# Rescheduling of the first-norm variance chain and the weight-splitting work across ScalarE, VectorE and GpSimd in the token-tile loop

A Trainium2 kernel in raw Bass, reviewed for correctness before it was run.

## The reference

~~~python
import numpy as np
import jax
import jax.numpy as jnp
def _softmax(x, axis=-1):
    return jax.nn.softmax(x, axis=axis)
def _gelu(x):
    return jax.nn.gelu(x, approximate=True)
def _silu(x):
    return jax.nn.silu(x)
def _sigmoid(x):
    return jax.nn.sigmoid(x)
def _layernorm(x, axis=-1, eps=1e-05):
    m = jnp.mean(x, axis=axis, keepdims=True)
    v = jnp.var(x, axis=axis, keepdims=True)
    return (x - m) / jnp.sqrt(v + eps)
def _scatter_add(tgt, idx, src, axis=0):
    return tgt.at[idx].add(src)
def _segment_sum(src, seg, n):
    return jax.ops.segment_sum(src, seg, n)
kernel_name = 'mk_seq_preln_d1_jaxref_r4_bd7513'
def setup_inputs(seed: int=0):
    np.random.seed(seed)
    _w = jnp.asarray
    def _L0_attn_setup():
        import jax, jax.numpy as jnp
        import numpy as np
        D_MODEL = 256
        N_HEADS = 16
        DH = D_MODEL // N_HEADS
        B, T = (4, 512)
        ROPE_BASE = 10000.0
        EPS = 1e-06
        def _rope(q, k, base=ROPE_BASE):
            half = q.shape[-1] // 2
            freqs = jnp.arange(half, dtype=q.dtype)
            inv_freq = base ** (-freqs / half)
            pos = jnp.arange(q.shape[2], dtype=q.dtype)
            ang = pos[:, None] * inv_freq[None, :]
            c = jnp.cos(ang)[None, None]
            s = jnp.sin(ang)[None, None]
            def rot(x):
                x1 = x[..., :half]
                x2 = x[..., half:2 * half]
                return jnp.concatenate([x1 * c - x2 * s, x1 * s + x2 * c], axis=-1)
            return (rot(q), rot(k))
        def _phi(x):
            return jax.nn.elu(x) + 1.0
        def _forward(x, Wq, Wk, Wv, Wo):
            Bx, Tx, D = x.shape
            H, dh = (N_HEADS, D // N_HEADS)
            q = (x @ Wq.T).reshape(Bx, Tx, H, dh).transpose(0, 2, 1, 3)
            k = (x @ Wk.T).reshape(Bx, Tx, H, dh).transpose(0, 2, 1, 3)
            v = (x @ Wv.T).reshape(Bx, Tx, H, dh).transpose(0, 2, 1, 3)
            q, k = _rope(q, k)
            q = _phi(q)
            k = _phi(k)
            qT = q.transpose(2, 0, 1, 3)
            kT = k.transpose(2, 0, 1, 3)
            vT = v.transpose(2, 0, 1, 3)
            def step(carry, qkv):
                K_sum, KV = carry
                q_t, k_t, v_t = qkv
                K_sum = K_sum + k_t
                KV = KV + k_t[..., :, None] * v_t[..., None, :]
                num = jnp.einsum('bhd,bhde->bhe', q_t, KV)
                den = jnp.maximum(jnp.einsum('bhd,bhd->bh', q_t, K_sum), EPS)
                return ((K_sum, KV), num / den[..., None])
            init = (jnp.zeros((Bx, H, dh), x.dtype), jnp.zeros((Bx, H, dh, dh), x.dtype))
            _, Y = jax.lax.scan(step, init, (qT, kT, vT))
            Y = Y.transpose(1, 0, 2, 3).reshape(Bx, Tx, D)
            return Y @ Wo.T
        key = jax.random.key(seed)
        kx, kq, kk, kv, ko = jax.random.split(key, 5)
        scale = 0.02
        return {'x': jax.random.normal(kx, (B, T, D_MODEL), jnp.float32), 'Wq': jax.random.normal(kq, (D_MODEL, D_MODEL), jnp.float32) * scale, 'Wk': jax.random.normal(kk, (D_MODEL, D_MODEL), jnp.float32) * scale, 'Wv': jax.random.normal(kv, (D_MODEL, D_MODEL), jnp.float32) * scale, 'Wo': jax.random.normal(ko, (D_MODEL, D_MODEL), jnp.float32) * scale}
    _L0_attn_in = _L0_attn_setup()
    def _L0_ffn_setup():
        import jax, jax.numpy as jnp
        import numpy as np
        DIM = 256
        HIDDEN = 512
        N_EXPERTS = 8
        TOP_K = 2
        EPS = 1e-06
        def rms_norm(x, scale, eps=EPS):
            ms = jnp.mean(jnp.square(x.astype(jnp.float32)), axis=-1, keepdims=True)
            s = scale.astype(jnp.float32) * jax.lax.rsqrt(ms + eps)
            return x * s.astype(x.dtype)
        def moe_linear(xf, ids, W):
            E = W.shape[0]
            out = jnp.zeros((xf.shape[0], W.shape[1]), dtype=xf.dtype)
            for e in range(E):
                out = out + jnp.where((ids == e)[:, None], xf @ W[e].T, 0.0)
            return out
        key = jax.random.key(seed)
        k1, k2, k3, k4 = jax.random.split(key, 4)
        x = jax.random.normal(k1, (4, 1024, DIM), dtype=jnp.float32)
        norm_scale = jnp.ones((DIM,), dtype=jnp.float32)
        w_router = jax.random.normal(k2, (N_EXPERTS, DIM), dtype=jnp.float32) / np.sqrt(DIM)
        lim_up = np.sqrt(6.0 / (DIM + 2 * HIDDEN))
        w_up = jax.random.uniform(k3, (N_EXPERTS, 2 * HIDDEN, DIM), dtype=jnp.float32, minval=-lim_up, maxval=lim_up)
        lim_dn = np.sqrt(6.0 / (HIDDEN + DIM))
        w_down = jax.random.uniform(k4, (N_EXPERTS, DIM, HIDDEN), dtype=jnp.float32, minval=-lim_dn, maxval=lim_dn)
        return {'x': x, 'norm_scale': norm_scale, 'w_router': w_router, 'w_up': w_up, 'w_down': w_down}
    _L0_ffn_in = _L0_ffn_setup()
    _d = {'L0_attn_x': _L0_attn_in['x'], 'L0_attn_Wq': _L0_attn_in['Wq'], 'L0_attn_Wk': _L0_attn_in['Wk'], 'L0_attn_Wv': _L0_attn_in['Wv'], 'L0_attn_Wo': _L0_attn_in['Wo'], 'L0_ffn_norm_scale': _L0_ffn_in['norm_scale'], 'L0_ffn_w_router': _L0_ffn_in['w_router'], 'L0_ffn_w_up': _L0_ffn_in['w_up'], 'L0_ffn_w_down': _L0_ffn_in['w_down']}
    _x0 = _d['L0_attn_x']
    _d['L0_attn_x'] = jax.random.normal(jax.random.fold_in(jax.random.key(seed), 1), (2, 2048, 256), dtype=_x0.dtype)
    del _x0
    return _d
def reference(L0_attn_x, L0_attn_Wq, L0_attn_Wk, L0_attn_Wv, L0_attn_Wo, L0_ffn_norm_scale, L0_ffn_w_router, L0_ffn_w_up, L0_ffn_w_down):
    def _L0_attn_ref(x, Wq, Wk, Wv, Wo):
        import jax, jax.numpy as jnp
        import numpy as np
        D_MODEL = 256
        N_HEADS = 16
        DH = D_MODEL // N_HEADS
        B, T = (4, 512)
        ROPE_BASE = 10000.0
        EPS = 1e-06
        def _rope(q, k, base=ROPE_BASE):
            half = q.shape[-1] // 2
            freqs = jnp.arange(half, dtype=q.dtype)
            inv_freq = base ** (-freqs / half)
            pos = jnp.arange(q.shape[2], dtype=q.dtype)
            ang = pos[:, None] * inv_freq[None, :]
            c = jnp.cos(ang)[None, None]
            s = jnp.sin(ang)[None, None]
            def rot(x):
                x1 = x[..., :half]
                x2 = x[..., half:2 * half]
                return jnp.concatenate([x1 * c - x2 * s, x1 * s + x2 * c], axis=-1)
            return (rot(q), rot(k))
        def _phi(x):
            return jax.nn.elu(x) + 1.0
        def _forward(x, Wq, Wk, Wv, Wo):
            Bx, Tx, D = x.shape
            H, dh = (N_HEADS, D // N_HEADS)
            q = (x @ Wq.T).reshape(Bx, Tx, H, dh).transpose(0, 2, 1, 3)
            k = (x @ Wk.T).reshape(Bx, Tx, H, dh).transpose(0, 2, 1, 3)
            v = (x @ Wv.T).reshape(Bx, Tx, H, dh).transpose(0, 2, 1, 3)
            q, k = _rope(q, k)
            q = _phi(q)
            k = _phi(k)
            qT = q.transpose(2, 0, 1, 3)
            kT = k.transpose(2, 0, 1, 3)
            vT = v.transpose(2, 0, 1, 3)
            def step(carry, qkv):
                K_sum, KV = carry
                q_t, k_t, v_t = qkv
                K_sum = K_sum + k_t
                KV = KV + k_t[..., :, None] * v_t[..., None, :]
                num = jnp.einsum('bhd,bhde->bhe', q_t, KV)
                den = jnp.maximum(jnp.einsum('bhd,bhd->bh', q_t, K_sum), EPS)
                return ((K_sum, KV), num / den[..., None])
            init = (jnp.zeros((Bx, H, dh), x.dtype), jnp.zeros((Bx, H, dh, dh), x.dtype))
            _, Y = jax.lax.scan(step, init, (qT, kT, vT))
            Y = Y.transpose(1, 0, 2, 3).reshape(Bx, Tx, D)
            return Y @ Wo.T
        return _forward(x, Wq, Wk, Wv, Wo)
    def _L0_ffn_ref(x, norm_scale, w_router, w_up, w_down):
        import jax, jax.numpy as jnp
        import numpy as np
        DIM = 256
        HIDDEN = 512
        N_EXPERTS = 8
        TOP_K = 2
        EPS = 1e-06
        def rms_norm(x, scale, eps=EPS):
            ms = jnp.mean(jnp.square(x.astype(jnp.float32)), axis=-1, keepdims=True)
            s = scale.astype(jnp.float32) * jax.lax.rsqrt(ms + eps)
            return x * s.astype(x.dtype)
        def moe_linear(xf, ids, W):
            E = W.shape[0]
            out = jnp.zeros((xf.shape[0], W.shape[1]), dtype=xf.dtype)
            for e in range(E):
                out = out + jnp.where((ids == e)[:, None], xf @ W[e].T, 0.0)
            return out
        B, S, D = x.shape
        skip = x
        xn = rms_norm(x, norm_scale)
        scores = (xn @ w_router.T).astype(jnp.float32)
        scores_topk, idx = jax.lax.top_k(scores, TOP_K)
        weights = jax.nn.softmax(scores_topk, axis=-1)
        xf = jnp.broadcast_to(xn[..., None, :], (B, S, TOP_K, D)).reshape(-1, D)
        ids = idx.reshape(-1)
        up = moe_linear(xf, ids, w_up)
        u, gate = jnp.split(up, 2, axis=-1)
        h = u * jax.nn.silu(gate)
        down = moe_linear(h, ids, w_down)
        down = down.reshape(B, S, TOP_K, D)
        out = jnp.sum(down * weights[..., None].astype(down.dtype), axis=-2)
        return out + skip
    x = L0_attn_x
    x = x + _L0_attn_ref(_layernorm(x, axis=-1), L0_attn_Wq, L0_attn_Wk, L0_attn_Wv, L0_attn_Wo)
    x = x + _L0_ffn_ref(_layernorm(x, axis=-1), L0_ffn_norm_scale, L0_ffn_w_router, L0_ffn_w_up, L0_ffn_w_down)
    return x
_drawn_inputs = setup_inputs
def setup_inputs(seed=0):
    import zlib
    import numpy as np
    out = dict(_drawn_inputs(seed))
    spreads = {'L0_ffn_norm_scale': (1.0, 0.2)}
    factors = {'L0_attn_Wq': 8.0, 'L0_attn_Wk': 8.0, 'L0_attn_Wv': 7.105, 'L0_attn_Wo': 7.157}
    for name, (base, spread) in spreads.items():
        noise = np.random.default_rng([zlib.crc32(name.encode()), seed]).standard_normal(out[name].shape)
        drawn = base * np.exp(spread * noise) if base else spread * noise
        out[name] = jnp.asarray(drawn.astype(out[name].dtype))
    for name, factor in factors.items():
        out[name] = (out[name] * factor).astype(out[name].dtype)
    return out
~~~

## The kernel before

This version passed the check below.

Parts that the change does not touch are left out, as marked.

~~~python
from contextlib import ExitStack
import concourse.bass as bass
from concourse import mybir
P = 128
ALU = mybir.AluOpType
ACT = mybir.ActivationFunctionType
F32 = mybir.dt.float32
BF16 = mybir.dt.bfloat16
F16 = mybir.dt.float16
U32 = mybir.dt.uint32
AX_X = mybir.AxisListType.X
LN_EPS, RMS_EPS, DEN_EPS = 1e-5, 1e-6, 1e-6
HEAD_DIM = 16
ROW = 260
TOKEN, W_SECOND, W_GAP, FIRST_EXPERT = 256, 257, 258, 259
RING = 4
PIECE = 512
RANGE = 2.0 ** 15
LOW_SHIFT = 2.0 ** 12
SQUARES_FLOOR = 1e-12
EXPONENT_BITS = 0x7F800000
def sizes(batches, length, dim, experts, hidden):
    tokens = batches * length
    tiles = tokens // P
    region = tokens + P
    routed = (2 * tokens + experts * (P - 1)) // P
    return tokens, tiles, region, routed
def block_kernel(nc, x, w_qk, w_v, w_o, rope, norm_scale, w_router, w_up, w_down, consts_f, consts_b,
                 token_ids, routed_rows, out, batches, length, experts, hidden):
    dim = x.shape[1]
    tokens, tiles, region, routed_tiles = sizes(batches, length, dim, experts, hidden)
    per_batch = tiles // batches
    heads = dim // HEAD_DIM
    KC = dim // P
    HC = hidden // P
    pad_region = experts * region
    assert batches == 2 and KC == 2 and heads == 16 and tiles % RING == 0 and HC == 4
    assert experts == 8 and hidden == 512
    x_out = out[0:tokens, :]
    with ExitStack() as ctx:
        def sb(name, shape, dt=F32):
            return ctx.enter_context(nc.sbuf_tensor(name, shape, dt))
        def psum(name, shape):
            return ctx.enter_context(nc.psum_tensor(name, shape, F32))
        def sem(name):
            return ctx.enter_context(nc.semaphore(name))
# ... lines 47 to 73 left out
        NF = consts_f.shape[1]
# ... lines 75 to 97 left out
        ones_b = cb[:, P:2 * P]
        ids = sb("ids", [P, tiles + 1], U32)
        xin = sb("xin", [P, RING, dim])
        stats1 = sb("stats1", [P, 2, 6])
# ... lines 102 to 280 left out
        def alive(n):
            return not isinstance(n, int) or 0 <= n < tiles
        def over_tiles(eng, step):
            for n in range(-3, 3 * RING):
                step(n, n % RING)
            with eng.Fori(3, tiles // RING - 1) as group:
                for u in range(RING):
                    step(group * RING + u, u)
            for n in range(tiles - RING, tiles + 4):
                step(n, n % RING)
        ps_gate, ps_up = [bank[0], bank[1]], [bank[2], bank[3]]
        ps_xrT, ps_hidT, ps_down = bank[4], bank[5], [bank[6], bank[7]]
        def piece_of(n, k):
            return (n - 3 * RING) * 2 + k
        assert 2 * (tiles - 4 * RING) == up_pieces and down_pieces == 16
        def down_pieces_of(n):
            if not isinstance(n, int) or n < tiles - RING:
                return [], []
            k = n - (tiles - RING)
            return ([2 * k], [2 * k + 1]) if k < RING else ([], [RING + k])
        down_pieces_last = range(3 * RING, down_pieces)
        def alive2(t):
            return not isinstance(t, int) or 0 <= t < routed_tiles
        def over_routed(eng, step):
            body = 2 * RING
# ... lines 306 to 317 left out
        def later(n, k=1):
            return not isinstance(n, int) or n >= k
        def store_pads(eng, some):
            eng.wait_ge(pads_ready, 1)
# ... lines 322 to 325 left out
        def _(sp):
            def x_rows(n, u):
                return bass.ds((u % 2) * length + (n // 2 if isinstance(n, int) else n_half(n, u)) * P, P)
            def n_half(n, u):
                return (n - (u % 2)) // 2
# ... lines 331 to 341 left out
            def step(n, u):
                m, um = n - 1, (u + 3) % RING
                if alive(m):
                    if not isinstance(m, int) or m + RING < tiles:
                        sp.wait_ge(x1_ready, m + 1)
                        load_x(m + RING, um)
# ... lines 348 to 353 left out
            for u in range(RING):
                sp.wait_ge(scattered[u], 32 * (tiles // RING))
            def load_rows(t, u):
                if not (isinstance(t, int) and t < RING):
                    sp.wait_ge(w_step, 3 * (t - RING + 1))
                start = sp.value_load(start_u[0:1, t:t + 1] if isinstance(t, int) else start_u[0:1, bass.ds(t, 1)],
                                      min_val=0, max_val=pad_region)
                sp.dma_start(xr[:, u, :], routed_rows[bass.ds(start, P), :]).then_inc(rows_loaded[u], 16)
# ... lines 362 to 370 left out
        def _(act):
# ... lines 372 to 395 left out
            def down_squares(e):
                act.wait_ge(down_in[e], 16)
                act.wait_ge(squares_ready, 2 * e + 1)
                nc.scalar.activation(unused[:, 0:2 * PIECE],
                                     down_sb[:, 2 + e * 2:4 + e * 2, :].rearrange("p j n -> p (j n)"),
                                     ACT.Square, accum_out=squares[:, 1, e:e + 1]).then_inc(squares_ready, 1)
            def split_high(p):
                act.wait_ge(low_ready, p + 1)
                nc.scalar.activation(up_sb[:, bass.ds(p, 1), :].rearrange("p j n -> p (j n)").bitcast(F16)[:, 0:PIECE],
                                     up_sb[:, bass.ds(p + 2, 1), :].rearrange("p j n -> p (j n)"),
                                     ACT.Copy, scale=w_scale[:, 0:1]).then_inc(high_ready, 1)
            def split_down_high(p):
                act.wait_ge(down_low_ready, p + 1)
                high = down_sb[:, p, :].bitcast(F16)[:, 0:PIECE]
                nc.scalar.activation(high, down_sb[:, p + 2, :], ACT.Copy,
                                     scale=w_scale[:, 1:2]).then_inc(down_high_ready, 1)
                act.wait_ge(down_high_ready, p + 1)
                nc.scalar.activation(down_small[:, p, :], high, ACT.Copy, scale=1 / LOW_SHIFT).then_inc(down_small_ready, 1)
            def step(n, u):
                nb = (u + 1) % 2
                m, x = n + 1, n + 2
                early, late = down_pieces_of(n)
                if isinstance(n, int) and 0 <= n < experts:
                    if n == 0:
                        load_up(0)
                        load_down(0)
                    else:
                        up_squares(n - 1)
                    if n < experts - 1:
                        load_up(n + 1)
                        load_down(n + 1)
                if not isinstance(n, int):
                    split_high(piece_of(n, 0))
                for p in early:
                    split_down_high(p)
                if alive(n):
                    act.wait_ge(qT_psum, n + 1)
                    if later(n):
                        act.wait_ge(num_psum, n)
                    for j in range(8):
                        nc.scalar.activation(q_head[:, j, :, :],
                                             ps_qT[:, 0:dim].rearrange("p (c t) -> p c t", c=KC),
                                             ACT.Copy, scale=head_mask[:, j:j + 1]).then_inc(q_head_ready, 1)
                    nc.scalar.activation(qT[:, :, :], ps_qT[:, 0:dim], ACT.Copy).then_inc(qT_ready, 1)
                if alive(m):
                    act.wait_ge(v_psum, m + 1)
                    if later(m, 2):
                        act.wait_ge(state_psum, m - 1)
                    nc.scalar.activation(
                        v_pad[:, nb, :, :].rearrange("p (a b) (c d) -> p a (b c) d", b=2, c=2)[:, :, 0:4:3, :],
                        ps_xv[:, dim:2 * dim], ACT.Copy).then_inc(v_ready, 1)
                if alive(n - 3):
                    act.wait_ge(gap_ready, n - 2)
                    if later(n - 3):
                        act.wait_ge(meta_ready, 3 * (n - 3))
                    nc.scalar.activation(egap[:, :], gap[:, :], ACT.Exp).then_inc(egap_ready, 1)
                    act.wait_ge(egap_ready, 2 * (n - 3) + 1)
                    nc.scalar.activation(gap1[:, :], egap[:, :], ACT.Copy, bias=1.0).then_inc(egap_ready, 1)
                if alive(n):
                    act.wait_ge(scores_psum, 4 * n + 2)
                    nc.scalar.activation(attn[:, 1, :, :], ps_scores[1][:, :], ACT.Copy).then_inc(attn_copied, 1)
                if alive(m):
                    act.wait_ge(rot_ready, m + 1)
                    if later(m):
                        act.wait_ge(phi_ready, m)
                    nc.scalar.activation(erot[:, :], rot[:, :], ACT.Exp).then_inc(exp_ready, 1)
                    nc.scalar.activation(rot1[:, :], rot[:, :], ACT.Copy, bias=1.0).then_inc(exp_ready, 1)
                if alive(n - 2):
                    act.wait_ge(xnT_psum, n - 1)
                    if later(n - 2):
                        act.wait_ge(logits_psum, n - 2)
                    nc.scalar.activation(xnT[:, :, :], ps_xv[:, 0:dim], ACT.Copy).then_inc(xnT_ready, 1)
                if alive(x):
                    act.wait_ge(xhatT_psum, x + 1)
                    if later(x, 2):
                        act.wait_ge(v_psum, x - 1)
                    nc.scalar.activation(xhatT[:, u % 2, :, :], ps_qT[:, dim:2 * dim], ACT.Copy).then_inc(xhatT_ready, 1)
                if not isinstance(n, int):
                    split_high(piece_of(n, 1))
                for p in late:
                    split_down_high(p)
                if isinstance(n, int) and 0 < n < experts:
                    down_squares(n - 1)
                if isinstance(n, int) and n == experts - 1:
                    up_squares(n)
                    down_squares(n)
                if alive(n):
                    act.wait_ge(num_psum, n + 1)
                    if later(n):
                        act.wait_ge(wo_psum, n)
                    nc.scalar.activation(yT[:, :, :], ps_num[:, 0:dim], ACT.Copy).then_inc(yT_ready, 1)
                if alive(m):
                    act.wait_ge(kT_psum, m + 1)
                    nc.scalar.activation(kT[:, :, :], ps_xv[:, dim:2 * dim], ACT.Copy).then_inc(kT_ready, 1)
            over_tiles(act, step)
            store_pads(act, range(experts // 2, experts))
            for p in down_pieces_last:
                split_down_high(p)
            def step2(t, u):
                b = u % 2
                if alive2(t + 1):
                    act.wait_ge(xrT_psum, t + 2)
                    nc.scalar.activation(xT_high[:, 1 - b, :, :], ps_xrT[:, 0:dim], ACT.Copy,
                                         scale=x_scale[:, :]).then_inc(xT_high_ready, 1)
                if alive2(t - 1):
                    act.wait_ge(hidT_psum, t)
                    nc.scalar.activation(hT_high, ps_hidT[:, :], ACT.Copy, scale=1 / LOW_SHIFT).then_inc(hT_high_ready, 1)
                if alive2(t):
                    act.wait_ge(gate_psum, t + 1)
                    if not (isinstance(t, int) and t < 1):
                        act.wait_ge(hid_ready, t)
                    nc.scalar.activation(sgate, ps_gate[b][:, :], ACT.Silu,
# ... lines 508 to 510 left out
        def _(dve):
            nc.vector.memset(v_pad[:, :, :, :], 0.0).then_inc(init_done, 1)
            nc.vector.memset(pad_rows[:, :], 0.0).then_inc(table_step, 1)
            def weights_here():
# ... lines 515 to 517 left out
                nc.vector.tensor_copy(pad_rows[:, TOKEN:TOKEN + 1].bitcast(U32),
                                      ids[:, tiles:tiles + 1]).then_inc(table_step, 1)
            def stats_first(n, u):
                dve.wait_ge(x_loaded[u], 4 * (n - u) + 16)
                if later(n, 2):
                    dve.wait_ge(mv1_ready, n - 1)
                nc.vector.bn_stats(stats1[:, u % 2, :], xin[:, u, :]).then_inc(stats1_ready, 1)
            def moments_first(n, u):
# ... lines 526 to 530 left out
                nc.vector.bn_aggr(mv1[:, b, :], stats1[:, b, :]).then_inc(mv1_ready, 1)
            def variance_first(n, u):
                b = u % 2
                dve.wait_ge(mv1_ready, n + 1)
# ... lines 535 to 552 left out
            def rope_table(n, u):
                i = n // 2 if isinstance(n, int) else (n - u % 2) // 2
                return rope_sb[:, bass.ds(i, 1), :].rearrange("p i n -> p (i n)")
            def rotate_cos(n, u):
# ... lines 557 to 626 left out
            def expert_input(n, u):
                dve.wait_ge(xhat2_ready, n + 1)
                dve.wait_ge(rms2_ready, n + 1)
                if not first_round(n):
                    dve.wait_ge(scattered[u], 8 * (n - u))
                nc.vector.scalar_tensor_tensor(rows[:, u, 0:dim], xhat2[:, :], rms2[:, :], scale_sb[:, :],
                                               ALU.mult, ALU.mult).then_inc(xn_ready, 1)
            def copy_logits(n):
                dve.wait_ge(logits_psum, n + 1)
                nc.vector.tensor_copy(scores8[:, :], ps_small[:, 256:256 + experts]).then_inc(route_step, 1)
# ... lines 637 to 702 left out
            def take_scales():
# ... lines 704 to 713 left out
                done(nc.vector.tensor_tensor(up_scale[:, :], w_scale[:, 0:1], x_scale[:, :], ALU.mult))
                done(nc.vector.reciprocal(unscale[:, :], up_scale[:, :]))
                done(nc.vector.tensor_tensor(hid_power[:, 0:1], powers[:, 0:1], powers[:, 2:3], ALU.mult))
                done(nc.vector.tensor_tensor(hid_power[:, 1:2], hid_power[:, 0:1], hid_power[:, 0:1], ALU.mult))
                done(nc.vector.scalar_tensor_tensor(hid_scale[:, :], hid_power[:, 1:2], RANGE * LOW_SHIFT, unscale[:, :],
                                                    ALU.mult, ALU.mult))
                done(nc.vector.scalar_tensor_tensor(down_scale[:, :], hid_power[:, 1:2], RANGE, w_scale[:, 1:2],
                                                    ALU.mult, ALU.mult))
                nc.vector.reciprocal(y_unscale[:, :], down_scale[:, :]).then_inc(low_ready, 2)
                dve.wait_ge(low_ready, 2)
                nc.vector.tensor_copy(scale_peak[:, :], y_unscale[:, :]).then_inc(down_low_ready, 2)
            def split_down_low(p):
                dve.wait_ge(down_high_ready, p + 1)
                parts = down_sb[:, p, :].bitcast(F16)
                nc.vector.scalar_tensor_tensor(parts[:, PIECE:2 * PIECE], down_sb[:, p + 2, :], w_scale[:, 1:2],
                                               parts[:, 0:PIECE], ALU.mult, ALU.subtract).then_inc(down_low_ready, 1)
            def split_low(p):
                dve.wait_ge(high_ready, p + 1)
                parts = up_sb[:, bass.ds(p, 1), :].rearrange("p j n -> p (j n)").bitcast(F16)
                nc.vector.scalar_tensor_tensor(parts[:, PIECE:2 * PIECE],
                                               up_sb[:, bass.ds(p + 2, 1), :].rearrange("p j n -> p (j n)"),
                                               w_scale[:, 0:1], parts[:, 0:PIECE], ALU.mult,
                                               ALU.subtract).then_inc(low_ready, 1)
            def step(n, u):
                m, a, r = n + 1, n - 1, n - 3
                um, ua, ur = (u + 1) % RING, (u + 3) % RING, (u + 1) % RING
                if isinstance(n, int) and n == -1:
                    weights_here()
                if isinstance(n, int) and n == experts:
                    sums_of_squares()
                if isinstance(n, int) and n == experts + 3:
                    take_scales()
                if alive(m):
                    rotate_cos(m, um)
                if alive(r):
                    copy_logits(r)
                if alive(m):
                    rotate_sin(m, um, 0)
                if alive(r):
                    top_values(r)
                if alive(m):
                    rotate_sin(m, um, 1)
                if alive(r):
                    top_gap(r)
                    top_experts(r, ur)
                if alive(a):
                    residual(a, ua)
                if alive(r):
                    one_hots(r, ur)
                if alive(a):
                    stats_second(a)
                if alive(r):
                    member_rows(r, ur)
                if alive(n):
                    mask(n, 0)
                if alive(a):
                    moments_second(a)
                if alive(n + 2):
                    norm1(n + 2, (u + 2) % RING)
                if alive(a):
                    variances_second(a)
                if not isinstance(n, int):
                    split_low(piece_of(n, 0))
                for p in down_pieces_of(n)[0]:
                    split_down_low(p)
                if alive(n):
                    mask(n, 2)
                    mask(n, 3)
                if alive(r):
                    rank_products(r, ur)
                    first_weight(r)
                if isinstance(n, int) and n == experts + 1:
                    bound_norms()
                if alive(m):
                    features(m, um)
                if alive(r):
                    rank_sums(r)
                    second_weight(r, ur)
                if alive(a):
                    norm2(a)
                if alive(r):
                    weight_gap(r, ur)
                if alive(n):
                    state_part(n, u)
                if alive(a):
                    expert_input(a, ua)
                if alive(m):
                    key_products(m, um)
                if alive(r):
                    places(r, ur)
                if alive(m):
                    key_sums(m)
                if alive(n + 3):
                    stats_first(n + 3, (u + 3) % RING)
                if alive(m):
                    denominators(m)
                if alive(n + 3):
                    moments_first(n + 3, (u + 3) % RING)
                if not isinstance(n, int):
                    split_low(piece_of(n, 1))
                for p in down_pieces_of(n)[1]:
                    split_down_low(p)
                if alive(n + 3):
                    variance_first(n + 3, (u + 3) % RING)
            over_tiles(dve, step)
            done = [2]
            def link(ins):
                done[0] += 1
                ins.then_inc(table_step, 1)
                dve.wait_ge(table_step, done[0])
            NT = routed_tiles
            dve.wait_ge(counts_psum, 1)
            link(nc.vector.tensor_copy(counts[:, :], ps_small[:, 272:272 + experts]))
            nc.vector.tensor_tensor(pad_u[:, :], region_start, counts[:, :], ALU.add).then_inc(pads_ready, 1)
            link(nc.vector.tensor_tensor(cmp_c[:, :, :], counts[:, :].unsqueeze(2).to_broadcast([P, experts, 32]),
                                         tile_starts.unsqueeze(1).to_broadcast([P, experts, 32]), ALU.is_gt))
            link(nc.vector.tensor_reduce(ntiles[:, :], cmp_c[:, :, :], AX_X, ALU.add))
            link(nc.vector.tensor_tensor(cum_prod[:, :, :], low_tri.rearrange("p (e f) -> p e f", e=experts),
                                         ntiles[:, :].unsqueeze(1).to_broadcast([P, experts, experts]), ALU.mult))
            link(nc.vector.tensor_reduce(cum[:, :], cum_prod[:, :, :], AX_X, ALU.add))
            link(nc.vector.tensor_tensor(past[:, :, :], tile_iota.unsqueeze(2).to_broadcast([P, NT, experts]),
                                         cum[:, :].unsqueeze(1).to_broadcast([P, NT, experts]), ALU.is_ge))
            link(nc.vector.tensor_reduce(expert_f[:, :], past[:, :, :], AX_X, ALU.add))
            link(nc.vector.tensor_tensor(past_n[:, :, :], past[:, :, :],
                                         ntiles[:, :].unsqueeze(1).to_broadcast([P, NT, experts]), ALU.mult))
            link(nc.vector.tensor_reduce(first_f[:, :], past_n[:, :, :], AX_X, ALU.add))
            link(nc.vector.tensor_tensor(start_f[:, :], tile_iota, first_f[:, :], ALU.subtract))
            link(nc.vector.tensor_scalar(start_f[:, :], start_f[:, :], float(P), None, ALU.mult))
            link(nc.vector.scalar_tensor_tensor(start_f[:, :], expert_f[:, :], float(region), start_f[:, :],
                                                ALU.mult, ALU.add))
            link(nc.vector.tensor_scalar(start_u[:, :], start_f[:, :], float(pad_region), None, ALU.min))
            link(nc.vector.tensor_scalar(expert_f[:, :], expert_f[:, :], float(experts - 1), None, ALU.min))
            nc.vector.tensor_copy(expert_u[:, :], expert_f[:, :]).then_inc(table_ready, 1)
            for p in down_pieces_last:
                split_down_low(p)
            def rows_low(t, u):
                b = u % 2
# ... lines 851 to 854 left out
            def hidden_product(t, u):
                b = u % 2
                dve.wait_ge(up_psum, t + 1)
                dve.wait_ge(sgate_ready, t + 1)
                if not (isinstance(t, int) and t < 2):
                    dve.wait_ge(hidT_psum, t - 1)
                nc.vector.scalar_tensor_tensor(hid[:, b, :], ps_up[b][:, :], hid_scale[:, :], sgate, ALU.mult,
# ... lines 862 to 867 left out
            def row_weights(t, u):
                dve.wait_ge(rows_loaded[u], 4 * (t - u) + 16)
                if not (isinstance(t, int) and t < RING):
                    dve.wait_ge(added, 16 * (t - RING + 1))
                e_t = expert_f[:, t:t + 1] if isinstance(t, int) else expert_f[:, bass.ds(t, 1)]
                nc.vector.tensor_tensor(is_first[:, :], xr[:, u, FIRST_EXPERT:FIRST_EXPERT + 1], e_t,
                                        ALU.is_equal).then_inc(w_step, 1)
# ... lines 875 to 897 left out
        def _(pool):
# ... lines 899 to 904 left out
            pool.dma_start(out[tokens:tokens + P, :], pad_rows[:, 0:dim]).then_inc(spare_zeroed, 16)
            def rstd_first(n, u):
                b = u % 2
                pool.wait_ge(var1_ready, n + 1)
# ... lines 909 to 951 left out
            def accumulate(n, u):
                pool.wait_ge(xhat2_ready, n + 1)
                if not first_round(n):
                    pool.wait_ge(acc_stored[u], 4 * (n - u))
                nc.gpsimd.tensor_tensor(acc[:, u, :], x1[:, :], xhat2[:, :], ALU.add).then_inc(acc_ready, 1)
            def token_column(n, u):
                if not first_round(n):
                    pool.wait_ge(scattered[u], 8 * (n - u))
                nc.gpsimd.tensor_copy(rows[:, u, TOKEN:TOKEN + 1].bitcast(U32),
                                      ids[:, n:n + 1] if isinstance(n, int) else ids[:, bass.ds(n, 1)]).then_inc(tok_ready, 1)
            def member_sum(n, u):
                b = u % 2
# ... lines 964 to 973 left out
                pool.wait_ge(tok_ready, n + 1)
                settle(pool)
                for k in range(2):
                    pool.indirect_dma_start(out=routed_rows[:, :],
                                            out_offset=bass.IndirectOffsetOnAxis(ap=slot_of[:, b, k:k + 1], axis=0),
                                            in_=rows[:, u, :], in_offset=None).then_inc(scattered[u], 16)
            def step(n, u):
                m, um, ua, ur = n + 1, (u + 1) % RING, (u + 3) % RING, (u + 1) % RING
                behind = isinstance(n, int) and n >= tiles
                if isinstance(n, int) and n == 0:
                    pool.wait_ge(weights_in, 16 * 8)
                if isinstance(n, int) and n == experts + 2:
                    pool.wait_ge(norms_ready, 2)
                    nc.gpsimd.tensor_tensor(inv_norms[:, :], norms2[:, :], minus_half.to_broadcast([P, 3]),
                                            ALU.pow).then_inc(inv_norms_ready, 1)
                if alive(m):
                    rotated(m, um)
                if alive(n - 4) and not behind:
                    scatter(n - 4, u)
                if alive(n):
                    mask(n, u)
                if alive(n - 3) and behind:
                    member_sum(n - 3, ur)
                if alive(n - 1):
                    roots_second(n - 1)
                    token_column(n - 1, ua)
                    accumulate(n - 1, ua)
                if alive(n):
                    state_sum(n, u)
                if alive(m):
                    scale_q(m, um)
                    key_sum(m, um)
                if alive(n + 3):
                    rstd_first(n + 3, (u + 3) % RING)
                if alive(n - 3) and not behind:
                    member_sum(n - 3, ur)
                if alive(n - 4) and behind:
                    scatter(n - 4, u)
            over_tiles(pool, step)
            for u in range(RING):
                pool.wait_ge(acc_stored[u], 16 * (tiles // RING))
            pool.wait_ge(spare_zeroed, 16)
            def step2(t, u):
                if not alive2(t - 1):
                    return
                t, u = t - 1, (u + 3) % RING
                pool.wait_ge(y_ready, t + 1)
                if not (isinstance(t, int) and t < 1):
                    pool.wait_ge(added, 16 * t)
                settle(pool)
                pool.indirect_dma_start(
                    out=out[:, :], out_offset=bass.IndirectOffsetOnAxis(ap=token_of[:, u, :], axis=0),
                    in_=y[:, u, :], in_offset=None, compute_op=ALU.add).then_inc(added, 16)
            over_routed(pool, step2)
            pool.wait_ge(added, 16 * routed_tiles)
        @block.tensor
        def _(pe):
            pe.wait_ge(consts_in, 16)
            pe.wait_ge(init_done, 4)
            def transposes(dst, src, chunks):
                for c in range(chunks):
                    last = nc.tensor.transpose(dst[:, c * P:(c + 1) * P], src[:, c * P:(c + 1) * P], ident)
                return last
            def product(dst, lhs, rhs, chunks):
                for c in range(chunks):
                    last = nc.tensor.matmul(dst, lhs(c), rhs(c), start=c == 0, stop=c == chunks - 1)
# ... lines 1040 to 1077 left out
            def attend(n, u):
# ... lines 1079 to 1083 left out
                for c in range(KC):
                    nc.tensor.matmul(ps_num[:, c * P:(c + 1) * P], state[:, b, c, :], qT[:, c, :],
                                     start=c == 0, stop=False, skip_group_check=True)
                for c in range(KC):
                    if c == 1:
                        pe.wait_ge(attn_dve, 3 * n + 3)
                        pe.wait_ge(attn_pool, n + 1)
                    for par in range(2):
                        for g in range(4):
                            last = nc.tensor.matmul(ps_num[32 * g:32 * g + 32, c * P:(c + 1) * P],
                                                    v_pad[:, b, 8 * c + 2 * g + par, :],
                                                    attn[:, 2 * (g // 2) + c, 2 * (g % 2) + par, :],
                                                    start=False, stop=c == KC - 1 and par == 1, skip_group_check=True)
                last.then_inc(num_psum, 1)
            def key_prefix(n, u):
# ... lines 1099 to 1106 left out
                k = phi[:, b, dim:2 * dim]
                nc.tensor.matmul(ps_small[:, 0:dim], causal, k, start=True, stop=False)
                nc.tensor.matmul(ps_small[:, 0:dim], ones, kacc[:, b, :], start=False, stop=True).then_inc(kcum_psum, 1)
                if later(n, 3):
                    pe.wait_ge(xnT_ready, n - 2)
# ... lines 1112 to 1117 left out
            def transpose_xn(n, u):
                pe.wait_ge(xn_ready, n + 1)
                if n + 3 < tiles if isinstance(n, int) else True:
                    pe.wait_ge(v_ready, n + 4)
                transposes(ps_xv, rows[:, u, 0:dim], KC).then_inc(xnT_psum, 1)
# ... lines 1123 to 1125 left out
            def ranks(n, u):
                pe.wait_ge(members_ready, n + 1)
                if later(n):
                    pe.wait_ge(macc_ready, n)
                if n + 2 < tiles if isinstance(n, int) else True:
                    pe.wait_ge(x1_ready, n + 3)
                else:
                    pe.wait_ge(route_step, 5 * n + 1)
                if isinstance(n, int) and n == experts - 2:
                    pe.wait_ge(square_sum_ready, 1)
                    nc.tensor.matmul(ps_small[:, 280:282], ones, square_sum[:, :], start=True,
                                     stop=True).then_inc(norms_psum, 1)
                nc.tensor.matmul(ps_small[:, 264:264 + experts], earlier, members[:, u % 2, :], start=True, stop=False)
                nc.tensor.matmul(ps_small[:, 264:264 + experts], ones_b, macc[:, :], start=False, stop=True).then_inc(ranks_psum, 1)
            def transpose_q(n, u):
                pe.wait_ge(qn_ready, n + 1)
# ... lines 1142 to 1144 left out
            def step(n, u):
# ... lines 1146 to 1150 left out
                if alive(n - 3):
                    if alive(n):
                        pe.wait_ge(kcum_read, n + 1)
                    else:
                        pe.wait_ge(rank_step, 2 * (n - 4) + 1)
                    logits(n - 3, ur)
# ... lines 1157 to 1176 left out
            over_tiles(pe, step)
            pe.wait_ge(macc_ready, tiles)
            pe.wait_ge(rank_step, 2 * tiles - 1)
            pe.wait_ge(route_step, 5 * tiles - 4)
            nc.tensor.matmul(ps_small[:, 272:272 + experts], ones_b, macc[:, :], start=True, stop=True).then_inc(counts_psum, 1)
            pe.wait_ge(low_ready, up_pieces + 2)
            pe.wait_ge(table_ready, 1)
            def transpose_rows(t, u):
                pe.wait_ge(rows_loaded[u], 4 * (t - u) + 16)
                if not (isinstance(t, int) and t < 1):
                    pe.wait_ge(xT_low_ready, t)
                transposes(ps_xrT, xr[:, u, 0:dim], KC).then_inc(xrT_psum, 1)
            def expert_of(t):
                return pe.value_load(expert_u[0:1, t:t + 1] if isinstance(t, int) else expert_u[0:1, bass.ds(t, 1)],
                                     min_val=0, max_val=experts - 1)
            def up(t, u, e):
                b = u % 2
                pe.wait_ge(xT_low_ready, t + 1)
                if not (isinstance(t, int) and t < 2):
                    pe.wait_ge(sgate_ready, t - 1)
                    pe.wait_ge(hid_ready, t - 1)
# ... lines 1198 to 1206 left out
            def transpose_hidden(t, u):
                pe.wait_ge(hid_ready, t + 1)
                if not (isinstance(t, int) and t < 1):
                    pe.wait_ge(hT_low_ready, t)
                transposes(ps_hidT, hid[:, u % 2, :], HC).then_inc(hidT_psum, 1)
            def down(t, u):
# ... lines 1213 to 1215 left out
                if isinstance(t, int) and t == 0:
                    pe.wait_ge(down_low_ready, down_pieces + 2)
                    pe.wait_ge(down_small_ready, down_pieces)
                if not (isinstance(t, int) and t < 2):
                    pe.wait_ge(y_ready, t - 1)
                high_low = down_of[:, bass.ds(e, 1), :].rearrange("p e n -> p (e n)")
# ... lines 1222 to 1231 left out
            def step2(t, u):
                e = expert_of(t) if alive2(t) else None
                if alive2(t + 1):
                    transpose_rows(t + 1, (u + 1) % RING)
# ... lines 1236 to 1242 left out
_B, _T, _D, _E, _H = 2, 2048, 256, 8, 512
def kernel(**inputs):
# ... lines 1245 to 1247 left out
    f32 = np.float32
    tokens, tiles, region, routed = sizes(_B, _T, _D, _E, _H)
    def arr(name):
        return np.asarray(inputs[name])
# ... lines 1252 to 1263 left out
    consts_b = np.concatenate([s < t, np.ones((P, P))], axis=1).astype(ml_dtypes.bfloat16)
    n = np.arange(tiles)
    token_ids = ((n % 2) * _T + (n // 2) * P)[None, :] + np.arange(P)[:, None]
    token_ids = np.concatenate([token_ids, tokens + np.arange(P)[:, None]], axis=1).astype(np.uint32)
# ... lines 1268 to 1283 left out
    }
    nc = bacc.Bacc("TRN2", target_bir_lowering=False, num_devices=1)
    aps = [nc.dram_tensor(k, a.shape, mybir.dt.from_np(a.dtype), kind="ExternalInput").ap() for k, a in arrays.items()]
    routed_rows = nc.dram_tensor("routed_rows", [_E * region + P, ROW], F32, kind="Internal").ap()
    out = nc.dram_tensor("out", [tokens + P, _D], F32, kind="ExternalOutput").ap()
# ... lines 1289 to 1292 left out
~~~

## The change

The change shortens stalls in the software-pipelined loop over token tiles. ScalarE issues both up-weight high halves at the start of a step, and VectorE spreads the matching low halves over earlier slots, where it would otherwise wait for other engines. The first layer norm's variance is taken one step later, near the start of the step for tile n+2 instead of at the end of the step for tile n+3, and GpSimd's inverse root is re-indexed to follow it. `denominators` moves ahead of `stats_first`, so that GpSimd can scale q sooner.

~~~diff
--- before.py
+++ after.py
@@ -425,8 +425,9 @@
                         load_up(n + 1)
                         load_down(n + 1)
                 if not isinstance(n, int):
                     split_high(piece_of(n, 0))
+                    split_high(piece_of(n, 1))
                 for p in early:
                     split_down_high(p)
                 if alive(n):
                     act.wait_ge(qT_psum, n + 1)
@@ -469,10 +470,8 @@
                     act.wait_ge(xhatT_psum, x + 1)
                     if later(x, 2):
                         act.wait_ge(v_psum, x - 1)
                     nc.scalar.activation(xhatT[:, u % 2, :, :], ps_qT[:, dim:2 * dim], ACT.Copy).then_inc(xhatT_ready, 1)
-                if not isinstance(n, int):
-                    split_high(piece_of(n, 1))
                 for p in late:
                     split_down_high(p)
                 if isinstance(n, int) and 0 < n < experts:
                     down_squares(n - 1)
@@ -742,12 +741,14 @@
                 if isinstance(n, int) and n == experts:
                     sums_of_squares()
                 if isinstance(n, int) and n == experts + 3:
                     take_scales()
-                if alive(m):
-                    rotate_cos(m, um)
                 if alive(r):
                     copy_logits(r)
+                if alive(m):
+                    rotate_cos(m, um)
+                if alive(n + 2):
+                    variance_first(n + 2, (u + 2) % RING)
                 if alive(m):
                     rotate_sin(m, um, 0)
                 if alive(r):
                     top_values(r)
@@ -755,8 +756,12 @@
                     rotate_sin(m, um, 1)
                 if alive(r):
                     top_gap(r)
                     top_experts(r, ur)
+                if not isinstance(n, int):
+                    split_low(piece_of(n, 0))
+                for p in down_pieces_of(n)[0]:
+                    split_down_low(p)
                 if alive(a):
                     residual(a, ua)
                 if alive(r):
                     one_hots(r, ur)
@@ -772,11 +777,12 @@
                     norm1(n + 2, (u + 2) % RING)
                 if alive(a):
                     variances_second(a)
                 if not isinstance(n, int):
-                    split_low(piece_of(n, 0))
-                for p in down_pieces_of(n)[0]:
-                    split_down_low(p)
+                    split_low(piece_of(n, 1))
+                if n < tiles if isinstance(n, int) else False:
+                    for p in down_pieces_of(n)[1]:
+                        split_down_low(p)
                 if alive(n):
                     mask(n, 2)
                     mask(n, 3)
                 if alive(r):
@@ -802,20 +808,17 @@
                 if alive(r):
                     places(r, ur)
                 if alive(m):
                     key_sums(m)
+                if alive(m):
+                    denominators(m)
                 if alive(n + 3):
                     stats_first(n + 3, (u + 3) % RING)
-                if alive(m):
-                    denominators(m)
+                if n >= tiles if isinstance(n, int) else False:
+                    for p in down_pieces_of(n)[1]:
+                        split_down_low(p)
                 if alive(n + 3):
                     moments_first(n + 3, (u + 3) % RING)
-                if not isinstance(n, int):
-                    split_low(piece_of(n, 1))
-                for p in down_pieces_of(n)[1]:
-                    split_down_low(p)
-                if alive(n + 3):
-                    variance_first(n + 3, (u + 3) % RING)
             over_tiles(dve, step)
             done = [2]
             def link(ins):
                 done[0] += 1
@@ -1002,10 +1005,10 @@
                     state_sum(n, u)
                 if alive(m):
                     scale_q(m, um)
                     key_sum(m, um)
-                if alive(n + 3):
-                    rstd_first(n + 3, (u + 3) % RING)
+                if alive(n + 2):
+                    rstd_first(n + 2, (u + 2) % RING)
                 if alive(n - 3) and not behind:
                     member_sum(n - 3, ur)
                 if alive(n - 4) and behind:
                     scatter(n - 4, u)
~~~

## The check

The check is the build for the chip, then a run in the instruction-level simulator with its race detector on. The run must end, and the outputs must be finite and agree with the reference within bounds. The ways it can end:

A. it passes
B. a data race: two accesses to the same memory (SBUF, PSUM or DRAM) that nothing orders, a PSUM bank conflict among them
C. a semaphore race: a wait that different increments can meet, or an increment or clear that is not ordered with a wait and can change what the wait sees
D. deadlock or hang: instructions wait on each other for ever, whether the build finds the cycle, the simulator stops, or the run times out
E. NaN or inf turns up in an output or on the way
F. wrong values: finite, but they differ from the reference by more than the check allows
G. a read of memory that was never written or still holds another tile's data, or an access out of bounds
H. the build refuses the kernel: no space, an operand or instruction that the hardware rules do not allow, or a check of the builder such as low-precision accumulation
I. the chip stops the program with an error

## The review, before the run

Here `tiles` is 32 and RING is 4. Python steps run from n = -3 to 11, the hardware loop covers 12 to 27, and the tail runs from 28 to 35. Engines are in order and joined only by semaphores, so every reordering must keep the cross-engine wait graph free of cycles.

**Up-weight splits.** `take_scales` adds 2 to `low_ready`, so `split_high(p)` with `wait_ge(low_ready, p + 1)` needs `split_low(p-2)`. Piece p writes slot p after raw piece p-2 has been consumed from it. In step n ScalarE issues pieces 2k and 2k+1 first, needing pieces 2k-2 and 2k-1 from VectorE's step n-1. VectorE then takes both low halves in order, each behind `high_ready`. Counts and order hold, and the 32 pieces over 16 steps are unchanged.

**Down-weight splits.** For n = 28..31 the even piece precedes the odd one. From n = 32 the single late piece keeps a late slot. The order of p is still monotonic on both engines. Safe.

**stats1 / mv1.** `stats_first(n+3)` and `moments_first(n+3)` stay in step n. `variance_first(n+2)` in step n reads moments made in step n-1. The buffers alternate by `u % 2`, and tile n+1's `norm1` ran in step n-1. No new overwrite appears. Coverage is complete: `variance_first` and `rstd_first` run for tiles 0..31 at n = -2..29.

**copy_logits before rotate_cos, denominators before stats_first.** Both are permutations of work whose producers belong to earlier positions. No cycle found, though part of the PE order is not shown.

**First-norm chain: least trusted.** The chain is `variance_first` (VectorE), `rstd_first` (GpSimd, `pool.wait_ge(var1_ready, n + 1)`), then `norm1` (VectorE). The body of `norm1` is not shown, but as the normalisation step it must consume the inverse root that `rstd_first` makes.

Before, GpSimd did `rstd_first(n + 3)` at the end of step n and VectorE used it in `norm1` of step n+1, a full step of slack. Now `variance_first(n + 2)`, `rstd_first(n + 2)` and `norm1(n + 2, ...)` all belong to step n. The GpSimd call was re-indexed but left behind `key_sum(m, um)`, near the end of the step.

VectorE's order in step n: `variance_first(n+2)`, `norm1(n+2)`, `variances_second(n-1)`, `features(n+1)`, `norm2(n-1)`, `denominators(n+1)`.

GpSimd's order in step n: `rotated(n+1)`, `mask(n)`, `roots_second(n-1)`, `accumulate(n-1)`, `state_sum(n)`, `scale_q(n+1)`, `key_sum(n+1)`, `rstd_first(n+2)`.

Take n = 1:
- VectorE stops in `norm1(3)` until `rstd_first(3)` has run.
- GpSimd must first pass `accumulate(0)`, which has `pool.wait_ge(xhat2_ready, n + 1)` with argument 0, a wait for 1.
- That increment comes from VectorE's `norm2(0)`, later in the same step than `norm1(3)`.
- `roots_second(0)` likewise needs `variances_second(0)`, also behind `norm1(3)`.

Neither engine can move.

The stall probably comes earlier, at n = -1. `norm1(1)` waits for `rstd_first(1)`, which sits behind `scale_q(0)` and `key_sum(0)`. Those need `features(0)` and `denominators(0)`, which VectorE issues after `norm1(1)`. Step -2 survives because GpSimd has nothing ahead of `rstd_first(0)`.

Nothing breaks the cycle: a second buffer does not help, because the wait is for a value not yet produced. Moving `rstd_first(n+2)` ahead of `roots_second` (and after `rotated`) would break it.

**Numerics, shapes and allocation** are untouched. Few reordered accesses run before the stall, so a race report first is unlikely.

Chances: A 5, B 2, C 1, D 89, E 0.5, F 1, G 1, H 0.5, I 0.

Forecast: D

## The result

The version deadlocked.

~~~text
DeadlockException: Deadlock detected!
simulate(): machine quiescent with 24 timeline(s) still parked — deadlock:
  core 0 I-1840: parked on SemWait { wait: SyncWait { sync_type: semaphore, id: 135, ant_name: Some("rstd1_ready"), wait_mode: sem_ge_imm, wait_value: Some(2), wait_reg: None }, receive_overhead_ns: 11 }
  core 0 I-4767: parked on SemWait { wait: SyncWait { sync_type: semaphore, id: 152, ant_name: Some("rden_ready"), wait_mode: sem_ge_imm, wait_value: Some(1), wait_reg: None }, receive_overhead_ns: 35 }
  core 0 I-4769: parked on DeviceAcquire { device: Engine { engine: Pool, component: WAIT_STAGE }, role: OTHER, parts: DeviceParts { mask: 65535, mode: 0 } }
  core 0 I-501: parked on SemWait { wait: SyncWait { sync_type: semaphore, id: 137, ant_name: Some("xhatT_psum"), wait_mode: sem_ge_imm, wait_value: Some(2), wait_reg: None }, receive_overhead_ns: 8 }
  core 0 I-503: parked on DeviceAcquire { device: Engine { engine: Activation, component: WAIT_STAGE }, role: OTHER, parts: DeviceParts { mask: 65535, mode: 0 } }
  core 0 I-504: parked on DeviceAcquire { device: Engine { engine: Activation, component: WAIT_STAGE }, role: OTHER, parts: DeviceParts { mask: 65535, mode: 0 } }
  core 0 I-5888: parked on DeviceAcquire { device: Engine { engine: PE, component: WAIT_STAGE }, role: OTHER, parts: DeviceParts { mask: 65535, mode: 0 } }
  core 0 I-5888: parked on SemWait { wait: SyncWait { sync_type: semaphore, id: 136, ant_name: Some("xhat_ready"), wait_mode: sem_ge_imm, wait_value: Some(2), wait_reg: None }, receive_overhead_ns: 29 }
  core 0 I-5889: parked on DeviceAcquire { device: Engine { engine: PE, component: WAIT_STAGE }, role: OTHER, parts: DeviceParts { mask: 65535, mode: 0 } }
  core 0 I-5891: parked on DeviceAcquire { device: Engine { engine: PE, component: WAIT_STAGE }, role: OTHER, parts: DeviceParts { mask: 65535, mode: 0 } }
  core 0 I-5892: parked on DeviceAcquire { device: Engine { engine: PE, component: WAIT_STAGE }, role: OTHER, parts: DeviceParts { mask: 65535, mode: 0 } }
  core 0 I-5893: parked on DeviceAcquire { device: Engine { engine: PE, component: WAIT_STAGE }, role: OTHER, parts: DeviceParts { mask: 65535, mode: 0 } }
  core 0 I-5894: parked on DeviceAcquire { device: Engine { engine: PE, component: WAIT_STAGE }, role: OTHER, parts: DeviceParts { mask: 65535, mode: 0 } }
  core 0 I-5896: parked on DeviceAcquire { device: Engine { engine: PE, component: WAIT_STAGE }, role: OTHER, parts: DeviceParts { mask: 65535, mode: 0 } }
[cut]
~~~

## The repair

A later version passed the same check. Against the failing version:

~~~diff
--- before.py
+++ after.py
@@ -983,37 +983,37 @@
             def step(n, u):
                 m, um, ua, ur = n + 1, (u + 1) % RING, (u + 3) % RING, (u + 1) % RING
                 behind = isinstance(n, int) and n >= tiles
                 if isinstance(n, int) and n == 0:
                     pool.wait_ge(weights_in, 16 * 8)
                 if isinstance(n, int) and n == experts + 2:
                     pool.wait_ge(norms_ready, 2)
                     nc.gpsimd.tensor_tensor(inv_norms[:, :], norms2[:, :], minus_half.to_broadcast([P, 3]),
                                             ALU.pow).then_inc(inv_norms_ready, 1)
+                if alive(n + 2):
+                    rstd_first(n + 2, (u + 2) % RING)
                 if alive(m):
                     rotated(m, um)
                 if alive(n - 4) and not behind:
                     scatter(n - 4, u)
                 if alive(n):
                     mask(n, u)
                 if alive(n - 3) and behind:
                     member_sum(n - 3, ur)
                 if alive(n - 1):
                     roots_second(n - 1)
                     token_column(n - 1, ua)
                     accumulate(n - 1, ua)
                 if alive(n):
                     state_sum(n, u)
                 if alive(m):
                     scale_q(m, um)
                     key_sum(m, um)
-                if alive(n + 2):
-                    rstd_first(n + 2, (u + 2) % RING)
                 if alive(n - 3) and not behind:
                     member_sum(n - 3, ur)
                 if alive(n - 4) and behind:
                     scatter(n - 4, u)
             over_tiles(pool, step)
             for u in range(RING):
                 pool.wait_ge(acc_stored[u], 16 * (tiles // RING))
             pool.wait_ge(spare_zeroed, 16)
             def step2(t, u):
~~~

## Which parts matter

Each of these was run through the same check:

- only the part of the repair at lines 992 to 992 (from `if alive(m):`) of the failing version: failed with a data race ("RaceCondition: Single-core race (core 0) / WRITE(rstd1) without proper synchronization with prior op WRITE(rstd1) which is Pool instruction #10, but this WRITE is only synchronized with Pool instructions through #7. / Prior Instruction I-4763 :  PL TensorTensor wait:S[var1_ready]>=1 out=[dt.float32@rstd1_set:[[2, 128], [1, 1]]] in=[dt.float32@var1_set:[[2, 128], [1, 1]], dt.float32@cf_set+703:[[704, 128], [1, 1]]] op=AluOpType.pow  update:S[rstd1_ready]++1")
- only the part of the repair at lines 1009 to 1010 (from `if alive(n + 2):`) of the failing version: deadlocked, as before

## Why

The fault is a wait cycle between VectorE and GpSimd in the prologue of `over_tiles`, which starts at step -3. It comes from an edit that followed another; by the code order the second, on GpSimd, is the one that closes the cycle, since `norm1(n + 2, ...)` already stood in step n. VectorE now calls `variance_first(n + 2, (u + 2) % RING)` and `norm1(n + 2, (u + 2) % RING)` in the same step. GpSimd's call became `rstd_first(n + 2, (u + 2) % RING)` but stayed behind `scale_q(m, um)` and `key_sum(m, um)`.

Before the change, GpSimd called `rstd_first(n + 3, ...)` near the end of step n, and VectorE needed the result only in `norm1` of the next step.

**Step -2.** On GpSimd, `alive(m)`, `alive(n)` and `alive(n - 1)` are all false, so nothing stands in front of `rstd_first(0)`. VectorE runs `variance_first(0)`, then `norm1(0)`. `rstd1_ready` reaches 1.

**Step -1** (m = 0, n + 2 = 1).
- VectorE in code order, after `weights_here()`: `rotate_cos(0)`, `variance_first(1)`, both `rotate_sin(0)` calls, `norm1(1)`, `features(0)`, `key_products(0)`, `key_sums(0)`, `denominators(0)`.
- GpSimd in code order: `rotated(0)`, `scale_q(0)`, `key_sum(0)`, `rstd_first(1)`.

VectorE's `norm1(1)` waits for `rstd_first(1)`, which GpSimd holds behind `scale_q(0)`. `scale_q(0)` waits for the reciprocal denominators of tile 0, which VectorE holds behind `norm1(1)`. Neither can move.

The message fits. One entry is parked on `rstd1_ready` with wait value 2, and another on `rden_ready` with wait value 1. The entry after the second is queued behind the Pool wait stage. The wait lines of `norm1`, `scale_q` and `denominators` are left out, so tying these entries to those functions rests on the semaphore names, the counts and the call order.

The other entries shown fit the same stall; the message is cut before the rest. PE is parked on `xhat_ready` at 2, by its name the output of the blocked norm. The entry on `xhatT_psum` at 2 fits ScalarE's `act.wait_ge(xhatT_psum, x + 1)` with x = 1.

**The repair** moves `rstd_first(n + 2, ...)` to the front of GpSimd's tile work in the step. Its printed wait is for `var1_ready`, which by its name `variance_first` raises, near the start of VectorE's step and ahead of `norm1(n + 2)`; the rest of its body is left out. The cycle is gone; this is a cure, because the order of the work changed and no check was bypassed.

The insertion and the deletion are two halves of one move:
- The insertion alone calls `rstd_first` twice per tile. That run stopped on a race of `WRITE(rstd1)` against `WRITE(rstd1)`, the earlier write having waited for `var1_ready` at 1, so on tile 0. It stopped on a fault of its own and does not show whether the insertion alone clears the cycle.
- The deletion alone leaves no call of `rstd_first` in the step. By the code, the first wait on `rstd1_ready` could then never be met, so it should stall one tile earlier and for a different reason. The run says only "deadlocked, as before"; its message is not shown.

The repair leaves the `split_high`, `split_low` and `split_down_low` moves as they were, as well as the new places of `copy_logits`, `denominators` and `variance_first`. With all of these the repaired version passed.

Not settled: whether another position would do, such as after `rotated` and before `scale_q` (not run).

## On a chip

Yes. By the code the two engines hold each other's next increment, and the PSUM page says that the ScalarE, VectorE and GpSimdE queues are strict FIFO, so neither could step past its wait. The hang-debugging page lists an unsatisfiable set of semaphore waits as a cause of hangs, which would surface as an execution timeout; this kernel was not run on a chip.

## The review in hindsight

The review forecast D and named the cause that the run shows. The step that decided it was writing out both engines' order for one step and seeing that `variance_first`, `rstd_first` and `norm1` of tile n+2 had come into the same step. It also placed the first stall: "`norm1(1)` waits for `rstd_first(1)`, which sits behind `scale_q(0)` and `key_sum(0)`." The parked waits on `rstd1_ready` and `rden_ready` agree.

Its main worked example, "Take n = 1", is a cycle that the run never reaches, because the prologue stops at step -1. Starting from the first step at which the calls become alive would have led straight to the message.

One argument was thin. On the down-weight splits it said "The order of p is still monotonic on both engines. Safe." For n = 28 to 31 VectorE's odd piece moved ahead of `mask(n, 2)`, while ScalarE's matching `split_down_high` stayed late in its step. Monotonic p does not show that ScalarE can get there. What ScalarE waits for before that point had to be checked against VectorE's new order. The conclusion held, since the repaired version keeps that order and passed.

Its proposed place, after `rotated` and before `roots_second`, differs from the repair's and was not run.

## What to carry to other kernels

When a software-pipelined stage is moved to a later step, list every engine that takes part in its chain and check that each link still lies early enough in its own engine's order. A re-indexed call that stays in its old place can end up behind work that waits for the chain's consumer. Trace the prologue from the first step at which the calls become alive, and go on until every stage is alive: here the first such step, -2, ran through and the cycle closed in the next. A moved call must be inserted and deleted together: here one half alone raced and the other half alone deadlocked.
